# A change to a kernel

A Trainium2 kernel in raw Bass. Each change is traced through the code before it is run; then its result is given, and at the end why.

## The inputs

From the reference program:

~~~python
kernel_name = 'mk_gps_d1_gnn_r8_a03f8e'
~~~

The reference program's inputs, by name, type and shape:

~~~text
x: float32 [6250, 256]
src: int32 [106250]
dst: int32 [106250]
L0_gnn_W: float32 [256, 256]
L0_gnn_a_src: float32 [8, 32]
L0_gnn_a_dst: float32 [8, 32]
L0_mix_Wqkv: float32 [1536, 256]
L0_mix_Wout: float32 [256, 512]
L0_mix_bout: float32 [256]
L0_ffn_gate_w: float32 [256, 16]
L0_ffn_gate_b: float32 [16]
L0_ffn_w1: float32 [16, 256, 512]
L0_ffn_b1: float32 [16, 512]
L0_ffn_w2: float32 [16, 512, 256]
L0_ffn_b2: float32 [16, 256]
L0_ffn_gamma: float32 [256]
L0_ffn_beta: float32 [256]
~~~

## The kernel

This version passes the check below. Parts that the changes do not touch are left out, as marked.

~~~python
from contextlib import ExitStack, contextmanager
import numpy as np
import concourse.bass as bass
from concourse import mybir
P = 128
N, C = 6250, 256
HEADS, HD = 8, 32
MH, MD = 8, 64
INNER = MH * MD
NE = 106250
EXPERTS, FF, TOPK = 16, 512, 2
EPS = 1e-5
TILES = -(-N // P)
LAST = N - (TILES - 1) * P
ETILES = -(-NE // P)
ELAST = NE - (ETILES - 1) * P
UNROLL = 16
# ... lines 18 to 22 left out
EXT = C + 2 * HEADS
ROW = C + HEADS
STILES = (N * TOPK + EXPERTS * (P - 1)) // P
STILES += -(STILES - 2) % 8
# ... lines 27 to 33 stand in the diff
XROW = C + 1
F32, I32, U32 = mybir.dt.float32, mybir.dt.int32, mybir.dt.uint32
ALU = mybir.AluOpType
ACT = mybir.ActivationFunctionType
X = mybir.AxisListType.X
class Steps:
    def __init__(self, engine, sem):
        self.engine, self.sem, self.n, self.base = engine, sem, 0, 0
    def done(self, instruction):
        self.go(instruction)
        self.engine.wait_ge(self.sem, self.base + self.n)
    def at(self, base):
        self.base, self.n = base, 0
    def go(self, instruction):
        self.n += 1
        instruction.then_inc(self.sem, 1)
@contextmanager
def by_two(engine, start, end):
    with engine.Fori(start // 2, end // 2) as half:
        yield half * 2
# ... lines 54 to 58 left out
def each_tile(engine, body):
    def both(t0, buffers):
        for b in buffers:
            body(t0, b)
    each_pair(engine, both)
def is_last(t0):
    return isinstance(t0, int) and t0 == TILES - 1
def is_group_last(g):
    return isinstance(g, int) and g == GROUPS - 1
def starts(t0):
    return isinstance(t0, int) and t0 == 0
def spread(ap, n):
    return ap.unsqueeze(2).to_broadcast([ap.shape[0], ap.shape[1], n])
def over(ap, n):
    return ap.unsqueeze(1).to_broadcast([ap.shape[0], n, ap.shape[1]])
def build(nc, x, src, dst, gnn_W, a_src, a_dst, Wqkv, Wout, bout, gate_w, gate_b, w1, b1, w2, b2,
          gamma, beta, out):
    ctx = ExitStack()
    with ctx:
        def sb(name, shape, dt=F32):
            return ctx.enter_context(nc.sbuf_tensor(name, shape, dt))
        def sem(name):
            return ctx.enter_context(nc.semaphore(name))
        def dram(name, shape, dt=F32):
            return nc.dram_tensor(name, shape, dt).ap()
        src_rows = dram("src_rows", (ETILES, P), I32)
# ... lines 85 to 90 stand in the diff
        bank = [ctx.enter_context(nc.psum_tensor(f"bank{i}", [P, 512], F32)) for i in range(8)]
        dve_on = sem("dve_on")
        pool_on = sem("pool_on")
        ident = sb("ident", [P, P])
        iota = sb("iota", [P, P])
        ones = sb("ones", [P, P])
        below = sb("below", [P, P])
        work = sb("work", [P, TILES, EXT])
        acc = sb("acc", [P, TILES, EXT])
        stats = sb("stats", [P, TILES, 6])
        mean = sb("mean", [P, TILES])
        rstd = sb("rstd", [P, TILES])
        small = sb("small", [P, TILES])
        wext = sb("wext", [P, 2, EXT])
        wkvT = sb("wkvT", [P, 2, 2 * INNER])
# ... lines 106 to 112 stand in the diff
        big = sb("big", [P, 8192])
        def flat(t):
            return t[:, :, :].rearrange("p t c -> p (t c)")
        work_f, acc_f = flat(work), flat(acc)
        def layer_stats(dve, steps, tiles=slice(0, TILES)):
            me, mo = stats[:, tiles, 1], stats[:, tiles, 4]
            mean_, rstd_, small_ = mean[:, tiles], rstd[:, tiles], small[:, tiles]
            steps.done(dve.tensor_tensor(mean_, me, mo, ALU.subtract))
            steps.done(dve.tensor_tensor(small_, mean_, mean_, ALU.mult))
            steps.done(dve.tensor_tensor(rstd_, stats[:, tiles, 2], stats[:, tiles, 5], ALU.add))
            steps.done(dve.tensor_scalar(rstd_, rstd_, 1.0 / C, EPS, ALU.mult, ALU.add))
            steps.done(dve.scalar_tensor_tensor(rstd_, small_, 0.25, rstd_, ALU.mult, ALU.add))
            steps.done(dve.tensor_tensor(mean_, me, mo, ALU.add))
            steps.done(dve.tensor_scalar(mean_, mean_, 0.5, None, ALU.mult))
        kv_raw = big[:, 0:2048].rearrange("p (r c) -> p r c", c=C)
        wout_raw = big[:, 2048:3072].rearrange("p (r c) -> p r c", c=INNER)
        a_bc = big[:, 3072:3584].rearrange("p (a c) -> p a c", a=2)
        prod = big[:, 3584:3840]
        hmean = big[:, 3840:3872].rearrange("p (c g) -> p c g", c=2)
        with ExitStack() as stage:
            def tmp(name, shape, dt=F32):
                return stage.enter_context(nc.sbuf_tensor(name, shape, dt))
# ... lines 135 to 155 left out
            w_in = sem("w_in")
# ... lines 157 to 174 left out
            with nc.Block() as block:
                @block.sync
                def _(sp):
# ... lines 178 to 185 left out
                    for q, rows in enumerate((src_rows, dst_rows)):
                        sp.dma_start(rows[ETILES - 1:ETILES, :], last_rows[0:1, q, :]).then_inc(tail_out, 16)
# ... lines 188 to 200 left out
                @block.scalar
                def _(act):
                    act.dma_start(wext[:, :, 0:C], gnn_W.rearrange("(c p) n -> p c n", p=P)).then_inc(w_in, 16)
# ... lines 204 to 210 stand in the diff
                        act.wait_ge(su_pe, f + 1)
                        to = wkvT[:, f // 2, (f % 2) * 512:(f % 2 + 1) * 512] if f < 4 else \
                            woutT[:, 2 * (f - 4):2 * (f - 3), :].rearrange("p a c -> p (a c)")
                        act.copy(to, bank[f][:, :]).then_inc(su_act, 1)
                @block.gpsimd
                def _(pool):
# ... lines 217 to 220 left out
                    steps.done(pool.memset(ones[:, :], 1.0))
                    steps.done(pool.memset(ident[:, :], 0.0))
                    steps.done(pool.affine_select(out=ident[:, :], in_=ident[:, :], compare_op=ALU.not_equal,
                                                  fill=1.0, base=0, pattern=[[-1, P]], channel_multiplier=1))
                    steps.done(pool.affine_select(out=below[:, :], in_=ones[:, :], compare_op=ALU.is_gt,
                                                  fill=0.0, base=0, pattern=[[1, P]], channel_multiplier=-1))
                    kw = dict(allow_small_or_imprecise_dtypes=True)
                    steps.done(pool.iota(iota[:, :], pattern=[[1, P]], base=0, channel_multiplier=0, **kw))
                    steps.done(pool.iota(node0[:, :], pattern=[[P, TILES]], base=0, channel_multiplier=0, **kw))
# ... lines 230 to 232 left out
                    pool.memset(acc_f, 0.0).then_inc(su_pool, 1)
                    pool.wait_ge(tk_ready, 1)
                    for c in range(PCH):
                        at = bass.IndirectOffsetOnAxis(ap=tki[:, c:c + 1], axis=0)
                        pool.indirect_dma_start(dst_g[:, c, :], None, dst_rows, at).then_inc(dst_got, 16)
                        pool.indirect_dma_start(src_g[:, c, :], None, src_rows, at).then_inc(src_got, 16)
# ... lines 239 to 241 left out
                def _(pe):
                    pe.wait_ge(w_in, 80)
# ... lines 244 to 256 left out
                    pe.matmul(bank[6][:, 0:2 * TILES], ones[:, :], cnt[:, :], start=True, stop=True).then_inc(counts_sum, 1)
# ... lines 258 to 264 left out
                def _(dve):
# ... lines 266 to 297 left out
                    dve.wait_ge(w_in, 80)
# ... lines 299 to 305 left out
                    for c in range(2):
                        grouped = wkvT[:, c, :].rearrange("p (g d) -> p g d", d=MD)
                        steps.done(dve.tensor_reduce(hmean[:, c, :], grouped, X, ALU.add))
                        steps.done(dve.tensor_scalar(hmean[:, c, :], hmean[:, c, :], 1.0 / MD, None, ALU.mult))
                        steps.done(dve.tensor_tensor(grouped, grouped, spread(hmean[:, c, :], MD), ALU.subtract))
# ... lines 311 to 322 left out
                    steps.done(dve.tensor_copy(src_cols[:, 512:PCH * P], bank[3][:, 0:half]))
        with ExitStack() as stage:
            def tmp(name, shape, dt=F32):
# ... lines 326 to 331 stand in the diff
            var_ready = sem("var_ready")
            pj_dve = sem("pj_dve")
            xn_ready = sem("xn_ready")
# ... lines 335 to 340 left out
            with nc.Block() as block:
                @block.sync
                def _(sp):
                    for q in range(4):
                        a, z = q * XCH, (q + 1) * XCH
                        sp.dma_start(work[:, a:z, 0:C], x[a * P:z * P, :].rearrange("(t p) c -> p t c", p=P)).then_inc(x_in, 16)
                    sp.wait_ge(last_zero, 1)
                    sp.dma_start(work[0:LAST, TILES - 1, 0:C], x[(TILES - 1) * P:N, :]).then_inc(x_in, 16)
                    def keep(t0, b):
# ... lines 350 to 361 stand in the diff
                    dve.wait_ge(x_in, 80)
                    with dve.Fori(0, TILES) as t:
                        dve.bn_stats(stats[:, bass.ds(t, 1), :].rearrange("p a c -> p (a c)"),
# ... lines 365 to 372 left out
                    def norm(t0, b):
                        t = t0 + b
                        dve.wait_ge(xn_turned, t + 1)
                        dve.tensor_scalar(xn[:, b, :], work_f[:, bass.ds(t * EXT, C)], mean[:, bass.ds(t, 1)],
                                          rstd[:, bass.ds(t, 1)], ALU.subtract, ALU.mult).then_inc(xn_ready, 1)
                    each_tile(dve, norm)
                @block.tensor
                def _(pe):
                    pe.sem_inc(proj_kept, 2)
                    def turn_and_project(t0, b):
# ... lines 383 to 385 left out
                        for c in range(2):
                            r = pe.transpose(bank[b][:, c * P:(c + 1) * P], xn[:, b, c * P:(c + 1) * P], ident[:, :])
                        r.then_inc(xn_turned, 1)
                        pe.wait_ge(xnT_ready, t + 1)
                        for c in range(2):
                            r = pe.matmul(bank[2 + b][:, 0:EXT], xnT[:, b, c * P:(c + 1) * P], wext[:, c, :],
                                          start=c == 0, stop=c == 1)
                        r.then_inc(proj_done, 1)
                    each_tile(pe, turn_and_project)
                @block.scalar
                def _(act):
                    act.wait_ge(var_ready, 1)
                    act.activation(rstd[:, :], rstd[:, :], ACT.Sqrt).then_inc(sqrted, 1)
                    def move(t0, b):
                        t = t0 + b
                        act.wait_ge(xn_turned, t + 3)
                        if not starts(t0):
# ... lines 403 to 408 stand in the diff
            def tmp(name, shape, dt=F32):
                return stage.enter_context(nc.sbuf_tensor(name, shape, dt))
# ... lines 411 to 421 left out
            GROUP = 7
            with nc.Block() as block:
                @block.vector
                def _(dve):
# ... lines 426 to 433 left out
                    dve.tensor_scalar(diag[:, :], ident[0:2 * HEADS, 0:2 * HEADS], ext1[:, 0:1], None,
                                      ALU.mult).then_inc(diag_ready, 1)
                    dve.wait_ge(amax_ready, 1)
                    steps.done(dve.tensor_copy(amax[:, :], bank[1][:, 0:2 * HEADS]))
                    dve.tensor_tensor(wexp[:, :, :], alpha, over(amax[:, 0:HEADS], TILES), ALU.subtract).then_inc(wexp_in, 1)
# ... lines 439 to 441 left out
                    with dve.Fori(0, TILES) as t:
                        rows = work_f[:, bass.ds(t * EXT, C)].rearrange("p (h d) -> p h d", d=HD)
                        dve.tensor_tensor(rows, rows, spread(wexp_f[:, bass.ds(t * HEADS, HEADS)], HD),
                                          ALU.mult).then_inc(rows_ready, 1)
                @block.tensor
                def _(pe):
                    pe.wait_ge(ext_ready, 1)
                    pe.transpose(bank[0][0:2 * HEADS, 0:P], ext2[:, :], ident[:, :]).then_inc(ext_turned, 1)
# ... lines 450 to 457 left out
                def _(sp):
                    tab = table.rearrange("(t p) c -> p t c", p=P)
                    with sp.Fori(0, TILES // GROUP) as g:
                        t0 = g * GROUP
                        sp.wait_ge(rows_ready, t0 + GROUP)
                        sp.dma_start(tab[:, bass.ds(t0, GROUP), :], work[:, bass.ds(t0, GROUP), 0:ROW]).then_inc(table_out, 16)
                    sp.wait_ge(table_out, 16 * (TILES // GROUP))
        got = big[:, 0:UNROLL * ROW].rearrange("p (s c) -> p s c", c=ROW)
        with ExitStack() as stage:
            def tmp(name, shape, dt=F32):
                return stage.enter_context(nc.sbuf_tensor(name, shape, dt))
# ... lines 469 to 497 left out
            with nc.Block() as block:
# ... lines 499 to 589 left out
                def _(dve):
# ... lines 591 to 597 left out
                    def add(k, s):
                        at = dve.snap(regs[s], min_val=0, max_val=(TILES - 1) * EXT)
# ... lines 600 to 604 left out
                    def kv_var_of(r):
                        dve.wait_ge(squared, r + 1)
                        steps.done(dve.tensor_reduce(kv_var[:, :], squares[:, :].rearrange("p (g d) -> p g d", d=MD), X, ALU.add))
                        dve.tensor_scalar(kv_var[:, :], kv_var[:, :], 1.0 / MD, EPS, ALU.mult, ALU.add).then_inc(var_in, 1)
                    def scale_k(r):
# ... lines 610 to 613 left out
                        dve.tensor_tensor(k_n[:, :].rearrange("p (g d) -> p g d", d=MD),
                                          KB[:, :].rearrange("p (g d) -> p g d", d=MD), spread(k_scale[:, :], MD),
                                          ALU.mult).then_inc(k_ready, 1)
# ... lines 617 to 643 left out
                    dve.tensor_copy(mixG[:, :, :].rearrange("p a c -> p (a c)"), bank[7][:, :]).then_inc(g_moved, 1)
                    with dve.Fori(TILES, ROUNDS) as r:
                        round_(r, False)
                    dve.wait_ge(summed, PAIRS + 4)
        with ExitStack() as stage2:
# ... lines 649 to 655 left out
            with ExitStack() as stage:
                def tmp(name, shape, dt=F32):
                    return stage.enter_context(nc.sbuf_tensor(name, shape, dt))
                cut = [0]
                def part_of_big(n, pattern, **kw):
                    a, cut[0] = cut[0], cut[0] + n
                    return big[:, a:cut[0]].rearrange(pattern, **kw)
                x_t = part_of_big(G * C, "p (i c) -> p i c", i=G)
# ... lines 664 to 670 stand in the diff
                stat = tmp("stat", [P, G, 6])
                mv = tmp("mv", [P, G, 2])
                rs = tmp("rs", [P, G])
                row2 = tmp("row2", [P, G, C])
                row2T = tmp("row2T", [P, 2, C])
                logits = tmp("logits", [P, G, EXPERTS])
# ... lines 677 to 691 left out
                js_in = sem("js_in")
                x_got = [sem(f"x_got{i}") for i in range(G)]
                jn_dve, ch_dve = sem("jn_dve"), sem("ch_dve")
                b1_turned, b1_kept = sem("b1_turned"), sem("b1_kept")
                preset = sem("preset")
                mixed = sem("mixed")
                x1_ready = sem("x1_ready")
                var2_ready, sqrt2 = sem("var2_ready"), sem("sqrt2")
                row2_ready, row2_turned, row2T_ready = sem("row2_ready"), sem("row2_turned"), sem("row2T_ready")
                gated, logits_read = sem("gated"), sem("logits_read")
# ... lines 702 to 706 left out
                def before(i):
                    return 1 if i == 0 else 2
                with nc.Block() as block:
# ... lines 710 to 716 stand in the diff
                        def load(g):
                            for i in range(G):
# ... lines 719 to 728 stand in the diff
                            load(g)
                        load(GROUPS - 1)
                        sp.wait_ge(js_in, 80)
                    @block.tensor
                    def _(pe):
# ... lines 734 to 736 left out
                        pe.wait_ge(js_in, 80)
                        pe.transpose(bank[7][:, 0:EXPERTS * FC], b1_raw[:, :], ident[0:EXPERTS * FC, 0:EXPERTS * FC]).then_inc(b1_turned, 1)
                        def mix(g, i):
                            t, b = g * G + i, i % 2
# ... lines 741 to 749 stand in the diff
                            pe.wait_ge(row2T_ready, t + 3 - before(i))
                            for c in range(2):
                                m = pe.transpose(bank[2 + b][:, c * P:(c + 1) * P], row2[:, i, c * P:(c + 1) * P], ident[:, :])
                            m.then_inc(row2_turned, 1)
                        def gates(g, i):
                            t, b = g * G + i, i % 2
                            out_ = bank[4][:, i * EXPERTS:(i + 1) * EXPERTS]
                            if i == 0:
# ... lines 758 to 765 stand in the diff
                            for i in range(G):
                                m = pe.matmul(bank[6][:, (i + 1) * EXPERTS:P].rearrange("p (i e) -> p i e", e=EXPERTS), ones[:, :],
                                              over(both[:, i, :], G - i), start=False, stop=i == G - 1)
                            m.then_inc(ranked, 1)
                        def group(g, more):
                            for i in range(G):
                                turn(g, i)
                                if more:
# ... lines 774 to 780 left out
                        with pe.Fori(0, GROUPS - 1) as g:
                            group(g, True)
                        group(GROUPS - 1, False)
                    @block.scalar
                    def _(act):
                        act.wait_ge(b1_turned, 1)
                        act.copy(b1T[:, :], bank[7][:, 0:EXPERTS * FC]).then_inc(b1_kept, 1)
                        def root(g):
                            act.wait_ge(var2_ready, g + 1)
                            act.activation(rs[:, :], rs[:, :], ACT.Sqrt).then_inc(sqrt2, 1)
                        def stage_(g, places):
                            for i in places:
# ... lines 793 to 796 left out
                                act.copy(work_f[:, bass.ds((g * G + i) * EXT, C)], row2[:, i, :]).then_inc(staged, 1)
                        def group(g, more):
                            for i in range(G):
                                act.wait_ge(row2_turned, g * G + i + 1)
                                act.copy(row2T[:, i % 2, :], bank[2 + i % 2][:, 0:C]).then_inc(row2T_ready, 1)
# ... lines 802 to 813 left out
                    def _(pool):
# ... lines 815 to 818 left out
                        pool.iota(dest[:, :, :], pattern=[[2 * P, G], [1, 2]], base=0, channel_multiplier=2, **kw).then_inc(preset, 1)
                        def send(g):
                            pool.wait_ge(meta_ready, g + 1)
                            for i in range(G):
                                pool.wait_ge(staged, g * G + i + 1)
                                pool.sem_inc(pool_on, 1)
                                for q in range(2):
                                    pool.indirect_dma_start(slots_x, bass.IndirectOffsetOnAxis(ap=slot[:, q, i:i + 1], axis=0),
                                                            stage_x[:, i, q, :], None, bounds_check=SLOTS - 1,
                                                            oob_is_err=False).then_inc(sent[i], 16)
                        with pool.Fori(0, GROUPS) as g:
                            send(g)
                        for i in range(G):
                            pool.wait_ge(sent[i], 32 * GROUPS)
                    @block.vector
                    def _(dve):
                        steps = Steps(dve, jn_dve)
# ... lines 836 to 838 left out
                        steps.done(dve.tensor_scalar(valid[:, :], node[:, :], float(LAST), None, ALU.is_lt))
                        steps.done(dve.tensor_scalar(beyond[:, :], node[:, :], float(LAST), float(SLOTS), ALU.is_ge, ALU.mult))
                        rsum_f = rsum[:, :, :].rearrange("p t h -> p (t h)")
# ... lines 842 to 850 stand in the diff
                                    rows = acc_f[:, bass.ds(t * EXT, C)]
# ... lines 852 to 867 stand in the diff
                        def stats_of(g, i):
                            t = g * G + i
                            dve.wait_ge(x1_ready, t + 3)
                            dve.sem_inc(dve_on, 1)
                            steps.go(dve.bn_stats(stat[:, i, :], acc_f[:, bass.ds(t * EXT, C)]))
                        chosen = Steps(dve, ch_dve)
                        SPREAD, CHOICE = G + 1, 2 * G + 22
                        def spread_of(g):
                            if starts(g):
# ... lines 877 to 883 stand in the diff
                            dve.wait_ge(ch_dve, chosen.base + chosen.n)
                            chosen.done(dve.tensor_scalar(rs[:, :], mv[:, :, 1], EPS, None, ALU.add))
                            dve.sem_inc(var2_ready, 1)
                        def invert(g):
                            dve.wait_ge(sqrt2, g + 1)
                            dve.sem_inc(dve_on, 1)
                            chosen.done(dve.reciprocal(rs[:, :], rs[:, :]))
                        def choose(g):
# ... lines 892 to 898 stand in the diff
                            dve.wait_ge(ch_dve, chosen.base + chosen.n)
                            dve.sem_inc(dve_on, 1)
                            for i in range(G):
                                chosen.go(dve.max_index(top8i[:, i, :], top8[:, i, :], logits[:, i, :]))
                            chosen.go(dve.tensor_copy(duo[:, :, :], top8[:, :, 0:2].rearrange("p i q -> p q i")))
                            dve.wait_ge(ch_dve, chosen.base + chosen.n)
                            chosen.go(dve.tensor_copy(topf[:, :, :], top8i[:, :, 0:2].rearrange("p i q -> p q i")))
                            chosen.done(dve.tensor_tensor(gap[:, :], duo[:, 1, :], duo[:, 0, :], ALU.subtract))
                            dve.sem_inc(e_in, 1)
                            for q in range(2):
                                chosen.go(dve.tensor_tensor(one[:, q, :, :], over(iota[:, 0:EXPERTS], G), spread(topf[:, q, :], EXPERTS), ALU.is_equal))
                            dve.wait_ge(ch_dve, chosen.base + chosen.n)
                            if last_group:
                                for q in range(2):
                                    dve.tensor_scalar(one[:, q, G - 1, :], one[:, q, G - 1, :], valid[:, 0:1], None, ALU.mult).then_inc(masked, 1)
                                dve.wait_ge(masked, 2)
                            chosen.done(dve.tensor_tensor(both[:, 0:G, :], one[:, 0, :, :], one[:, 1, :, :], ALU.add))
# ... lines 916 to 960 left out
            with ExitStack() as stage:
                def tmp(name, shape, dt=F32):
                    return stage.enter_context(nc.sbuf_tensor(name, shape, dt))
# ... lines 964 to 980 left out
                with nc.Block() as block:
                    @block.gpsimd
                    def _(pool):
                        kw = dict(allow_small_or_imprecise_dtypes=True)
                        pool.memset(fill[:, 0:C], 0.0)
                        pool.memset(fill[:, C:XROW], float(2 * TILES * P)).then_inc(fill_set, 1)
                        pool.iota(scol[:, :], pattern=[[1, STILES]], base=0, channel_multiplier=0, **kw)
                        pool.iota(region0[:, :], pattern=[[REGION, EXPERTS]], base=0, channel_multiplier=0, **kw).then_inc(rt_set, 1)
                    @block.sync
                    def _(sp):
                        regs = [sp.alloc_register(f"fill{e}") for e in range(EXPERTS)]
                        sp.wait_ge(fill_set, 1)
                        sp.dma_start(slots_x[NULL_ROW:SLOTS, :], fill[:, :]).then_inc(filled, 16)
                        sp.wait_ge(fill_at_set, 1)
                        sp.load(regs, fill_at[0:1, :])
                        for e in range(EXPERTS):
                            at = sp.snap(regs[e], min_val=0, max_val=NULL_ROW - P)
                            sp.dma_start(slots_x[bass.ds(at, P), :], fill[:, :]).then_inc(filled, 16)
                        sp.wait_ge(filled, 16 * (EXPERTS + 1))
                    @block.scalar
                    def _(act):
                        act.dma_start(b2_bc[:, :], b2.rearrange("e c -> (e c)").partition_broadcast(P)).then_inc(b2_in, 16)
                        act.wait_ge(b2_in, 16)
                    @block.vector
                    def _(dve):
# ... lines 1006 to 1015 left out
                        steps.done(dve.scalar_tensor_tensor(shift[:, :], shift[:, :], float(P), region0[:, :], ALU.mult, ALU.add))
                        steps.done(dve.tensor_tensor(ecmp[:, :, :], over(eend[:, :], STILES), spread(scol[:, :], EXPERTS), ALU.is_le))
# ... lines 1018 to 1021 left out
                        steps.done(dve.tensor_tensor(plan[:, 2:STILES, 2], expert[:, 2:STILES], expert[:, 0:STILES - 2], ALU.not_equal))
                        steps.done(dve.tensor_scalar(real[:, :], eidx[:, :], float(EXPERTS), None, ALU.is_lt))
                        steps.done(dve.tensor_tensor(ecmp[:, :, :], over(iota[0:1, 0:EXPERTS], STILES), spread(eidx[:, :], EXPERTS), ALU.is_equal))
                        steps.done(dve.tensor_tensor(ecmp[:, :, :], ecmp[:, :, :], over(shift[:, :], STILES), ALU.mult))
                        steps.done(dve.tensor_reduce(srow[:, :], ecmp[:, :, :], X, ALU.add))
                        steps.done(dve.scalar_tensor_tensor(srow[:, :], scol[:, :], float(P), srow[:, :], ALU.mult, ALU.add))
                        steps.done(dve.tensor_scalar(srow[:, :], srow[:, :], -float(NULL_ROW), None, ALU.add))
                        steps.done(dve.tensor_tensor(srow[:, :], srow[:, :], real[:, :], ALU.mult))
                        steps.done(dve.tensor_scalar(plan[:, :, 0], srow[:, :], float(NULL_ROW), None, ALU.add))
                        steps.done(dve.memset(plan[:, :, 3], 0))
            with ExitStack() as stage:
                def tmp(name, shape, dt=F32):
                    return stage.enter_context(nc.sbuf_tensor(name, shape, dt))
# ... lines 1035 to 1047 stand in the diff
                y_out = [sem(f"y_out{b}") for b in range(2)]
                x1_shifted = sem("x1_shifted")
                with nc.Block() as block:
                    @block.sync
# ... lines 1052 to 1062 stand in the diff
                            other = sp.snap(regs[1], min_val=0, max_val=1)
                            sp.wait_ge(h_done, s + 1)
                            sp.dma_start(w1_s[:, b, :, :], w1[bass.ds(e, 1), :, :].rearrange("a (c p) f -> p (a c) f", p=P),
                                         cond=other).then_inc(w1_got[b], 16)
# ... lines 1067 to 1127 stand in the diff
                        def relu(s0, b):
                            s = s0 + b
                            act.load(e_reg, plan[0:1, bass.ds(s, 1), 1:2].rearrange("p a q -> p (a q)"))
# ... lines 1131 to 1137 left out
                        with by_two(act, 0, STILES) as s0:
                            relu(s0, 0)
                            relu(s0, 1)
                    @block.vector
                    def _(dve):
                        e_reg = dve.alloc_register("expert_dve")
# ... lines 1144 to 1150 stand in the diff
                            e = dve.snap(e_reg, min_val=0, max_val=EXPERTS - 1)
                            dve.wait_ge(y_done, s + 3)
                            if not (isinstance(s, int) and s < 2):
                                dve.wait_ge(y_out[b], 8 * (s - b))
                            dve.tensor_tensor(res[:, b, :], bank[4 + b][:, 0:C], b2_bc[:, bass.ds(e * C, C)], ALU.add).then_inc(y_ready, 1)
# ... lines 1156 to 1162 left out
                        with dve.Fori(1, (STILES - 2) // 8) as h:
                            eight(h * 8)
                        move_out(STILES - 2, 0, 0)
                        move_out(STILES - 1, 1, 1)
                    @block.gpsimd
                    def _(pool):
# ... lines 1169 to 1173 left out
                        def shift_x1(t):
                            rows = acc_f[:, bass.ds(t * EXT, C)]
                            pool.tensor_tensor(rows, rows, beta_bc[:, :], ALU.add).then_inc(x1_shifted, 1)
# ... lines 1177 to 1188 left out
                        for b in range(2):
                            pool.wait_ge(y_out[b], 8 * STILES)
            with ExitStack() as stage:
# ... lines 1192 to 1200 left out
                with nc.Block() as block:
                    @block.sync
                    def _(sp):
                        def load(g):
# ... lines 1205 to 1208 left out
                            if full < G:
                                sp.dma_start(y_got[0:LAST, g % 2, full, :, :], moe_t[TILES - 1, 0:LAST, :, :]).then_inc(y_in[g % 2], 16)
                        def store(g):
# ... lines 1212 to 1215 left out
                            if full < G:
                                sp.dma_start(out[(TILES - 1) * P:N, :], work[0:LAST, TILES - 1, 0:C]).then_inc(o_out, 16)
# ... lines 1218 to 1222 left out
                        sp.wait_ge(o_out, 16 * (GROUPS + 1))
                    @block.scalar
                    def _(act):
                        with act.Fori(0, GROUPS) as g:
# ... lines 1227 to 1230 left out
                            for i in range(G):
                                rows = work_f[:, bass.ds((g * G + i) * EXT, C)]
# ... lines 1233 to 1235 left out
                    def _(pool):
                        with pool.Fori(0, GROUPS) as g:
                            for i in range(G):
                                rows = work_f[:, bass.ds((g * G + i) * EXT, C)]
                                pool.wait_ge(scaled, g * G + i + 1)
                                pool.tensor_tensor(rows, rows, gamma_bc[:, :], ALU.mult).then_inc(stretched, 1)
                    @block.vector
                    def _(dve):
# ... lines 1244 to 1247 left out
                        def sums(g, b):
                            steps.at(g * STEPS)
                            dve.wait_ge(y_in[b], 8 * (g - b) + 16 + (16 if is_group_last(g) else 0))
                            for q in range(2):
                                for i in range(G):
                                    rows = work_f[:, bass.ds((g * G + i) * EXT, C)]
                                    steps.go(dve.scalar_tensor_tensor(rows, y_got[:, b, i, q, :], share_f[:, bass.ds(g * G + i + q * TILES, 1)],
                                                                      rows, ALU.mult, ALU.add))
                                dve.wait_ge(cb_dve, steps.base + steps.n)
# ... lines 1257 to 1261 left out
                            dve.wait_ge(cb_dve, steps.base + steps.n)
# ... lines 1263 to 1271 left out
                        def final(g):
                            for i in range(G):
                                t = g * G + i
                                rows = work_f[:, bass.ds(t * EXT, C)]
                                dve.wait_ge(stretched, t + 1)
                                dve.tensor_tensor(rows, rows, acc_f[:, bass.ds(t * EXT, C)], ALU.add).then_inc(o_ready, 1)
# ... lines 1278 to 1304 left out
~~~

## The check

Each version is built for the chip and then run in the instruction-level simulator with its race detector on. The run must end, and the outputs must be finite and agree with the reference within bounds. A version can fail by a data race, a semaphore race, a deadlock, NaN or inf, wrong values, a read of memory that it has not written, or a refusal by the build. The simulator fills memory that was never written with NaN and refuses most reads of bytes that still belong to an earlier tile.

## Change 1, to the kernel above

~~~diff
--- before.py
+++ after.py
@@ -27,7 +27,7 @@
 FC = FF // P
 G = 7
 GROUPS = TILES // G
-assert GROUPS * G == TILES and (TILES - 1) % 4 == 0
+assert GROUPS * G == TILES and (TILES - 1) % 4 == 0 and STILES % 4 == 2
 REGION = (TILES + 1) * P
 NULL_ROW = EXPERTS * REGION
 SLOTS = NULL_ROW + P
@@ -85,6 +85,7 @@
         dst_rows = dram("dst_rows", (ETILES, P), I32)
         pair_acc_d = dram("pair_acc_d", (PCH * P,), I32)
         xnT_d = dram("xnT_d", (TILES, P, C))
+        xb_d = dram("xb_d", (TILES * P, C))
         table = dram("table", (TILES * P, ROW))
         slots_x = dram("slots_x", (SLOTS, XROW))
         moe_d = dram("moe_d", (2 * TILES * P, C))
@@ -106,7 +107,7 @@
         wq = sb("wq", [P, 4, C])
         woutT = sb("woutT", [P, 4, C])
         mixG = sb("mixG", [P, 2, C])
-        bout_row = sb("bout_row", [1, C])
+        bout_bc = sb("bout_bc", [P, C])
         src_cols = sb("src_cols", [P, PCH * P], I32)
         dst_cols = sb("dst_cols", [P, PCH * P + 2])
         pair_acc = sb("pair_acc", [1, PCH * P], I32)
@@ -204,7 +205,7 @@
                     act.dma_start(kv_raw, Wqkv[INNER:3 * INNER, :].rearrange("(r p) c -> p r c", p=P)).then_inc(w_in, 16)
                     act.dma_start(wout_raw, Wout.rearrange("(r p) c -> p r c", p=P)).then_inc(w_in, 16)
                     act.dma_start(wq[:, :, :], Wqkv[0:INNER, :].rearrange("(r p) c -> p r c", p=P)).then_inc(w_in, 16)
-                    act.dma_start(bout_row[:, :], bout.rearrange("(a c) -> a c", a=1)).then_inc(w_in, 16)
+                    act.dma_start(bout_bc[:, :], bout.partition_broadcast(P)).then_inc(w_in, 16)
                     for q, a in enumerate((a_src, a_dst)):
                         act.dma_start(a_bc[:, q, :], a.rearrange("h d -> (h d)").partition_broadcast(P)).then_inc(bc_in, 16)
                     for f in range(6):
@@ -326,6 +327,9 @@
                 return stage.enter_context(nc.sbuf_tensor(name, shape, dt))
             xn = tmp("xn", [P, 2, C])
             xnT = tmp("xnT", [P, 2, C])
+            xb = tmp("xb", [P, 2, C])
+            xb_ready = sem("xb_ready")
+            xb_out = [sem(f"xb_out{b}") for b in range(2)]
             x_in = sem("x_in")
             last_zero = sem("last_zero")
             sqrted = sem("sqrted")
@@ -350,12 +354,23 @@
                         sp.wait_ge(xnT_ready, t0 + b + 1)
                         sp.dma_start(xnT_d[bass.ds(t0 + b, 1), :, :].rearrange("a p c -> p (a c)"),
                                      xnT[:, b, :]).then_inc(xnT_kept[b], 16)
+                        sp.wait_ge(xb_ready, t0 + b + 1)
+                        sp.dma_start(xb_d[bass.ds((t0 + b) * P, P), :], xb[:, b, :]).then_inc(xb_out[b], 16)
                     each_tile(sp, keep)
                     sp.wait_ge(xnT_kept[0], 16 * (TILES // 2 + 1))
                     sp.wait_ge(xnT_kept[1], 16 * (TILES // 2))
+                    sp.wait_ge(xb_out[0], 16 * (TILES // 2 + 1))
+                    sp.wait_ge(xb_out[1], 16 * (TILES // 2))
                 @block.gpsimd
                 def _(pool):
                     pool.memset(work[:, TILES - 1, :], 0.0).then_inc(last_zero, 1)
+                    pool.wait_ge(x_in, 80)
+                    def add_bout(t0, b):
+                        t = t0 + b
+                        if not starts(t0):
+                            pool.wait_ge(xb_out[b], 8 * t0)
+                        pool.tensor_tensor(xb[:, b, :], work_f[:, bass.ds(t * EXT, C)], bout_bc[:, :], ALU.add).then_inc(xb_ready, 1)
+                    each_tile(pool, add_bout)
                 @block.vector
                 def _(dve):
                     steps = Steps(dve, pj_dve)
@@ -403,6 +418,7 @@
                             act.wait_ge(xnT_kept[b], 8 * t0)
                         act.copy(xnT[:, b, :], bank[b][:, 0:C]).then_inc(xnT_ready, 1)
                         act.wait_ge(proj_done, t + 1)
+                        act.wait_ge(xb_ready, t + 1)
                         act.copy(work_f[:, bass.ds(t * EXT, EXT)], bank[2 + b][:, 0:EXT]).then_inc(proj_kept, 1)
                     each_tile(act, move)
         with ExitStack() as stage:
@@ -664,7 +680,7 @@
                 xnT_t = part_of_big(G * C, "p (i c) -> p i c", i=G)
                 stage_x = part_of_big(G * 2 * XROW, "p (i q c) -> p i q c", i=G, q=2)
                 gate = tmp("gate", [P, 2, EXPERTS])
-                gate_b_row = tmp("gate_b_row", [1, EXPERTS])
+                gate_b_bc = tmp("gate_b_bc", [P, EXPERTS])
                 b1_raw = tmp("b1_raw", [EXPERTS * FC, P])
                 rsum = tmp("rsum", [P, TILES, HEADS])
                 gat = tmp("gat", [P, 2, C])
@@ -710,7 +726,7 @@
                     @block.sync
                     def _(sp):
                         sp.dma_start(gate[:, :, :], gate_w.rearrange("(c p) e -> p c e", p=P)).then_inc(js_in, 16)
-                        sp.dma_start(gate_b_row[:, :], gate_b.rearrange("(a c) -> a c", a=1)).then_inc(js_in, 16)
+                        sp.dma_start(gate_b_bc[:, :], gate_b.partition_broadcast(P)).then_inc(js_in, 16)
                         sp.dma_start(b1_raw[:, :], b1.rearrange("e (f p) -> (e f) p", p=P)).then_inc(js_in, 16)
                         sp.dma_start(gamma_bc[:, :], gamma.partition_broadcast(P)).then_inc(js_in, 16)
                         sp.dma_start(beta_bc[:, :], beta.partition_broadcast(P)).then_inc(js_in, 16)
@@ -719,10 +735,7 @@
                                 t = g * G + i
                                 if not starts(g):
                                     sp.wait_ge(x1_ready, t - G + 3)
-                                if is_group_last(g) and i == G - 1:
-                                    sp.dma_start(x_t[0:LAST, i, :], x[t * P:N, :]).then_inc(x_got[i], 16)
-                                else:
-                                    sp.dma_start(x_t[:, i, :], x[bass.ds(t * P, P), :]).then_inc(x_got[i], 16)
+                                sp.dma_start(x_t[:, i, :], xb_d[bass.ds(t * P, P), :]).then_inc(x_got[i], 16)
                                 sp.dma_start(xnT_t[:, i, :], xnT_d[bass.ds(t, 1), :, :].rearrange("a p c -> p (a c)")).then_inc(x_got[i], 16)
                         load(0)
                         with sp.Fori(1, GROUPS - 1) as g:
@@ -741,9 +754,8 @@
                             pe.wait_ge(x_got[i], 32 * g + 32)
                             pe.wait_ge(x1_ready, t + 3 - before(i))
                             for c in range(2):
-                                pe.matmul(bank[b][:, 0:C], xnT_t[:, i, c * P:(c + 1) * P], mixG[:, c, :], start=c == 0, stop=False)
-                            pe.matmul(bank[b][:, 0:C], ones[0:1, :], bout_row[:, :], start=False, stop=False)
-                            pe.matmul(bank[b][:, 0:C], ident[:, :], x_t[:, i, :], start=False, stop=True).then_inc(mixed, 1)
+                                m = pe.matmul(bank[b][:, 0:C], xnT_t[:, i, c * P:(c + 1) * P], mixG[:, c, :], start=c == 0, stop=c == 1)
+                            m.then_inc(mixed, 1)
                         def turn(g, i):
                             t, b = g * G + i, i % 2
                             pe.wait_ge(row2_ready, t + 1)
@@ -758,8 +770,8 @@
                                 pe.wait_ge(logits_read, g + 1)
                             pe.wait_ge(row2T_ready, t + 3)
                             for c in range(2):
-                                pe.matmul(out_, row2T[:, b, c * P:(c + 1) * P], gate[:, c, :], start=c == 0, stop=False)
-                            pe.matmul(out_, ones[0:1, :], gate_b_row[:, :], start=False, stop=True).then_inc(gated, 1)
+                                m = pe.matmul(out_, row2T[:, b, c * P:(c + 1) * P], gate[:, c, :], start=c == 0, stop=c == 1)
+                            m.then_inc(gated, 1)
                         def rank(g):
                             pe.wait_ge(both_ready, g + 1)
                             pe.matmul(bank[6][:, 0:P], below[:, :], both[:, :, :].rearrange("p i e -> p (i e)"), start=True, stop=False)
@@ -842,9 +854,15 @@
                         first = steps.n
                         def sweep(g, join):
                             if join is not None:
-                                steps.at(first + join * 2 * G)
+                                steps.at(first + join * 3 * G)
                             if g is not None and not starts(g):
                                 dve.wait_ge(staged, g * G)
+                            def normed(i):
+                                if g is not None and i < G:
+                                    dve.tensor_scalar(row2[:, i, :], acc_f[:, bass.ds((g * G + i) * EXT, C)], mv[:, i, 0:1],
+                                                      rs[:, i:i + 1], ALU.subtract, ALU.mult).then_inc(row2_ready, 1)
+                            normed(0)
+                            normed(1)
                             for i in range(G):
                                 if join is not None:
                                     t, b = join * G + i, i % 2
@@ -852,16 +870,14 @@
                                     steps.go(dve.tensor_tensor(gat[:, b, :].rearrange("p (h d) -> p h d", d=HD),
                                                                rows.rearrange("p (h d) -> p h d", d=HD),
                                                                spread(rsum_f[:, bass.ds(t * HEADS, HEADS)], HD), ALU.mult))
-                                if g is not None:
-                                    dve.tensor_scalar(row2[:, i, :], acc_f[:, bass.ds((g * G + i) * EXT, C)], mv[:, i, 0:1],
-                                                      rs[:, i:i + 1], ALU.subtract, ALU.mult).then_inc(row2_ready, 1)
+                                normed(i + 2)
                                 if join is not None:
                                     if i > 0:
                                         stats_of(join, i - 1)
-                                        dve.wait_ge(jn_dve, steps.base + 2 * i + 1)
-                                    else:
-                                        dve.wait_ge(jn_dve, steps.base + 1)
+                                    dve.wait_ge(jn_dve, steps.base + (3 * i + 1))
+                                    steps.go(dve.tensor_tensor(gat[:, b, :], gat[:, b, :], x_t[:, i, :], ALU.add))
                                     dve.wait_ge(mixed, t + 1)
+                                    dve.wait_ge(jn_dve, steps.base + (3 * i + 2))
                                     dve.tensor_tensor(rows, gat[:, b, :], bank[b][:, 0:C], ALU.add).then_inc(x1_ready, 1)
                             if join is not None:
                                 stats_of(join, G - 1)
@@ -877,7 +893,7 @@
                                 chosen.at(0)
                             else:
                                 chosen.at(g * (SPREAD + 1) + (g - 1) * CHOICE)
-                            dve.wait_ge(jn_dve, first + (g + 1) * 2 * G)
+                            dve.wait_ge(jn_dve, first + (g + 1) * 3 * G)
                             dve.sem_inc(dve_on, 1)
                             for i in range(G):
                                 chosen.go(dve.bn_aggr(mv[:, i, :], stat[:, i, :]))
@@ -892,7 +908,8 @@
                             last_group = is_group_last(g)
                             chosen.at((GROUPS if last_group else g + 2) * (SPREAD + 1) + g * CHOICE - (0 if last_group else 1))
                             dve.wait_ge(gated, (g + 1) * G)
-                            chosen.done(dve.tensor_copy(logits[:, :, :].rearrange("p i e -> p (i e)"), bank[4][:, 0:G * EXPERTS]))
+                            chosen.done(dve.tensor_tensor(logits[:, :, :], bank[4][:, 0:G * EXPERTS].rearrange("p (i e) -> p i e", e=EXPERTS),
+                                                          over(gate_b_bc[:, :], G), ALU.add))
                             dve.sem_inc(logits_read, 1)
                             for i in range(G):
                                 chosen.go(dve.max(top8[:, i, :], logits[:, i, :]))
@@ -1035,13 +1052,13 @@
                 w1_s = big[:, 0:2048].rearrange("p (b c f) -> p b c f", b=2, c=2)
                 w2_s = big[:, 2048:4096].rearrange("p (b c f) -> p b c f", b=2, c=4)
                 hid = big[:, 4096:5120].rearrange("p (b f s) -> p b f s", b=2, f=4)
-                in_s = big[:, 5120:5120 + 2 * XROW].rearrange("p (b c) -> p b c", b=2)
-                inT = big[:, 5636:6148].rearrange("p (b c) -> p b c", b=2)
-                res = big[:, 6148:6660].rearrange("p (b c) -> p b c", b=2)
+                inT = big[:, 5120:5632].rearrange("p (b c) -> p b c", b=2)
+                res = big[:, 5632:6144].rearrange("p (b c) -> p b c", b=2)
+                in_s = big[:, 6144:6144 + 4 * XROW].rearrange("p (m c) -> p m c", m=4)
                 goal = tmp("goal", [P, 8, 1], I32)
                 w1_got = [sem(f"w1_got{b}") for b in range(2)]
                 w2_got = [sem(f"w2_got{b}") for b in range(2)]
-                in_got = [sem(f"in_got{b}") for b in range(2)]
+                in_got = [sem(f"in_got{m}") for m in range(4)]
                 in_turned, inT_ready = sem("in_turned"), sem("inT_ready")
                 h_done, h_ready = sem("h_done"), sem("h_ready")
                 y_done, y_ready = sem("y_done"), sem("y_ready")
@@ -1052,11 +1069,12 @@
                     def _(sp):
                         r_reg = sp.alloc_register("row_sp")
                         regs = [sp.alloc_register(f"plan_sp{q}") for q in range(2)]
-                        def rows(s, b):
+                        def rows(s, m):
                             sp.load(r_reg, plan[0:1, bass.ds(s, 1), 0:1].rearrange("p a q -> p (a q)"))
                             r = sp.snap(r_reg, min_val=0, max_val=NULL_ROW)
-                            sp.wait_ge(inT_ready, s + 1)
-                            sp.dma_start(in_s[:, b, :], slots_x[bass.ds(r, P), :]).then_inc(in_got[b], 16)
+                            if not (isinstance(s, int) and s < 4):
+                                sp.wait_ge(inT_ready, s - 1)
+                            sp.dma_start(in_s[:, m, :], slots_x[bass.ds(r, P), :]).then_inc(in_got[m], 16)
                         def weights(s, b):
                             sp.load(regs, plan[0:1, bass.ds(s, 1), 1:3].rearrange("p a q -> p (a q)"))
                             e = sp.snap(regs[0], min_val=0, max_val=EXPERTS - 1)
@@ -1067,61 +1085,65 @@
                             sp.wait_ge(y_done, s + 1)
                             sp.dma_start(w2_s[:, b, :, :], w2[bass.ds(e, 1), :, :].rearrange("a (c p) f -> p (a c) f", p=P),
                                          cond=other).then_inc(w2_got[b], 16)
-                        rows(0, 0)
-                        rows(1, 1)
+                        for s in range(4):
+                            rows(s, s)
                         weights(0, 0)
-                        with by_two(sp, 0, STILES - 2) as s:
-                            rows(s + 2, 0)
-                            weights(s + 1, 1)
-                            rows(s + 3, 1)
-                            weights(s + 2, 0)
-                        weights(STILES - 1, 1)
+                        def step(s, i):
+                            rows(s + i + 4, i)
+                            weights(s + i + 1, (i + 1) % 2)
+                        with sp.Fori(0, STILES // 4 - 1) as h:
+                            for i in range(4):
+                                step(h * 4, i)
+                        for s in range(STILES // 4 * 4 - 4, STILES - 1):
+                            if s + 4 < STILES:
+                                rows(s + 4, s % 4)
+                            weights(s + 1, (s + 1) % 2)
                     @block.tensor
                     def _(pe):
                         pe.sem_inc(inT_ready, 2)
                         pe.sem_inc(h_done, 2)
                         pe.sem_inc(y_done, 2)
                         pe.sem_inc(y_ready, 2)
-                        def turn(s, b, got):
-                            pe.wait_ge(in_got[b], got)
+                        def turn(s, i):
+                            pe.wait_ge(in_got[i % 4], 4 * (s - i) + 16 * (i // 4 + 1))
+                            b = i % 2
                             for c in range(2):
-                                m = pe.transpose(bank[b][:, c * P:(c + 1) * P], in_s[:, b, c * P:(c + 1) * P], ident[:, :])
+                                m = pe.transpose(bank[b][:, c * P:(c + 1) * P], in_s[:, i % 4, c * P:(c + 1) * P], ident[:, :])
                             m.then_inc(in_turned, 1)
-                        def hidden(s, b, got):
+                        def hidden(s, i):
+                            b = i % 2
                             pe.wait_ge(inT_ready, s + 3)
-                            pe.wait_ge(w1_got[b], got)
+                            pe.wait_ge(w1_got[b], 8 * (s - b) + 16)
                             for f in range(FC):
                                 for c in range(2):
                                     m = pe.matmul(bank[2 + b][:, f * P:(f + 1) * P], w1_s[:, b, c, f * P:(f + 1) * P],
                                                   inT[:, b, c * P:(c + 1) * P], start=c == 0, stop=c == 1)
                             m.then_inc(h_done, 1)
-                        def down(s, b, got):
+                        def down(s, i):
+                            b = i % 2
                             pe.wait_ge(h_ready, s + 1)
-                            pe.wait_ge(w2_got[b], got)
+                            pe.wait_ge(w2_got[b], 8 * (s - b) + 16)
                             pe.wait_ge(y_ready, s + 1)
                             for f in range(FC):
                                 m = pe.matmul(bank[4 + b][:, 0:C], hid[:, b, f, :], w2_s[:, b, f, :], start=f == 0, stop=f == FC - 1)
                             m.then_inc(y_done, 1)
-                        turn(0, 0, 16)
-                        turn(1, 1, 16)
-                        hidden(0, 0, 16)
-                        turn(2, 0, 32)
-                        hidden(1, 1, 16)
-                        turn(3, 1, 32)
-                        down(0, 0, 16)
-                        def two(s, more):
-                            hidden(s, 0, 8 * s + 16)
-                            if more:
-                                turn(s + 2, 0, 8 * s + 32)
-                            down(s - 1, 1, 8 * s)
-                            hidden(s + 1, 1, 8 * s + 16)
-                            if more:
-                                turn(s + 3, 1, 8 * s + 32)
-                            down(s, 0, 8 * s + 16)
-                        with by_two(pe, 2, STILES - 2) as s:
-                            two(s, True)
-                        two(STILES - 2, False)
-                        down(STILES - 1, 1, 8 * STILES)
+                        def step(s0, i):
+                            s = s0 + i
+                            hidden(s, i)
+                            if not (isinstance(s, int) and s >= STILES - 2):
+                                turn(s + 2, i + 2)
+                            if not (isinstance(s, int) and s == 0):
+                                down(s - 1, i + 3 if i == 0 else i - 1)
+                        turn(0, 0)
+                        turn(1, 1)
+                        for i in range(4):
+                            step(0, i)
+                        with pe.Fori(1, STILES // 4) as h:
+                            for i in range(4):
+                                step(h * 4, i)
+                        for i in range(STILES % 4):
+                            step(STILES - STILES % 4, i)
+                        down(STILES - 1, 1)
                     @block.scalar
                     def _(act):
                         e_reg = act.alloc_register("expert_act")
@@ -1144,7 +1166,7 @@
                         def move_in(s, b, m):
                             dve.wait_ge(in_turned, s + 1)
                             dve.wait_ge(h_done, s + 1)
-                            dve.tensor_copy(goal[:, m, :], in_s[:, b, C:XROW])
+                            dve.tensor_copy(goal[:, m, :], in_s[:, m % 4, C:XROW])
                             dve.tensor_copy(inT[:, b, :], bank[b][:, 0:C]).then_inc(inT_ready, 1)
                         def move_out(s, b, m):
                             dve.load(e_reg, plan[0:1, bass.ds(s, 1), 1:2].rearrange("p a q -> p (a q)"))
~~~

### Trace

1. Hunks in order.
- Assert gains `STILES % 4 == 2`.
- New DRAM tensor `xb_d` [6272, 256].
- `bout_row` [1,C] becomes `bout_bc` [P,C]; its DMA on `w_in` broadcasts.
- Projection stage: `xb` [P,2,C], `xb_ready`, `xb_out[0..1]`. SP stores `xb`, Pool writes it from `work_f` and `bout_bc`, ACT waits on `xb_ready`.
- `gate_b_row` becomes `gate_b_bc` [P,16], still on `js_in`.
- `load` reads `xb_d` into `x_t` for every tile.
- `mix` loses two matmuls, one of them the read of `x_t`; `gates` loses one.
- `sweep`: 3 steps a tile on `jn_dve`, `normed` moved two places ahead, new add of `x_t` into `gat`.
- `spread_of` waits on `jn_dve` with 3·G; `choose` adds the bias to what it reads from `bank[4]`.
- Expert stage: `in_s` has four slots, four `in_got`, SP and PE loops unrolled by four, `goal` reads `in_s[:, m % 4]`.

2. Constants. TILES = 49, LAST = 106, GROUPS = 7. STILES = (12500 + 2032)//128 = 113; -(111) % 8 = 1, so 114, and 114 % 4 = 2. The assert holds. `big`: `inT` 5120–5632, `res` 5632–6144, `in_s` 6144–7172 (4·257 = 1028), below 8192 and disjoint.

3. Space. A [1,C] tile reserves its bytes on all partitions, so `bout_bc` and `gate_b_bc` cost nothing more. `xb` adds 2 KiB in one stage; the total cannot be formed from the printed lines.

4. `add_bout` inputs. Pool waits `x_in` ≥ 80: four chunks and the tail, five DMAs. The tail follows `last_zero`, so rows 106–127 of tile 48 are zero and `xb` holds `bout` there, finite. `bout_bc` is one of five ACT DMAs on `w_in`, awaited at 80 in the earlier block. All three operands are fp32 in SBUF, legal for GpSimd.

5. Can ACT overwrite `work` tile t before Pool reads it? `act.wait_ge(xb_ready, t + 1)` stands before the copy, and Pool's add for tile t raises `xb_ready` to t+1. Ordered.

6. `xb` reuse. Tile 2 (t0 = 2, b = 0) waits `xb_out[0]` ≥ 16, the store of tile 0; tile 48 waits 384 = 24 stores. The final waits 400 and 384 match 25 and 24 stores. A cycle? SP for tile t needs `xnT_ready` t+1 (ACT) and `xb_ready` t+1 (Pool); Pool needs only SP's store of t−2; ACT at t needs Pool at t. Every arrow points to an earlier tile or a later stage, so nothing hangs. `xb_d` is complete before the block ends.

7. `jn_dve` counts, join j, base = first + 21j. i = 0: mult is step 1, wait base+1, add is step 2, wait base+2. i = 1: mult 3, `stats_of(0)` 4, wait base+4, add 5, wait base+5. i = 6: mult 18, stats 19, add 20; the closing `stats_of` is 21 = 3·G. The waits 3i+1 and 3i+2 name these steps, and `spread_of` waits first + 21(g+1). `rows` is overwritten only after the mult that read it.

8. Does DVE read `x_t[:, i, :]` before its DMA lands? In the passing code the only reader was `pe.matmul(..., ident[:, :], x_t[:, i, :], ...)`, behind `pe.wait_ge(x_got[i], 32 * g + 32)`. The new reader is
`steps.go(dve.tensor_tensor(gat[:, b, :], gat[:, b, :], x_t[:, i, :], ALU.add))`,
and it stands before `dve.wait_ge(mixed, t + 1)`. No DVE line waits on `x_got`. The hunk shows the sweep loop whole between the mult and the `x_t` add: `normed`, `stats_of`, and a wait on `jn_dve`.
- Join 0, i = 0: `sweep` is called with `join` = 0; the waits before the add are on DVE's own `jn_dve`. Nothing from PE or SP has been awaited in the printed lines. SP issues `x_t[:, 0, :]` after five `js_in` DMAs.
- i = 1: DVE has seen `mixed` ≥ 1, which is PE after `x_got[0]` ≥ 32. `stats_of` waits `x1_ready`, raised by DVE. `x_got[1]` is another semaphore and is not covered.
- Middle, join 3, i = 0 (t = 21): SP issues the load after `x1_ready` ≥ 17. DVE has seen `mixed` ≥ 21, covering tile 20 and `x_got[6]`. The wait `staged` ≥ g·G comes from ACT copies of `row2` of an earlier group.
- Last, t = 48: DVE has seen `mixed` ≥ 48, not 49.
DVE lines 836–838 and the callers of `sweep` (916–960) are left out. The Trainium skill, "DMA: Bandwidth & Descriptors", states that only the full completion count of a DMA means its data has landed, and that completion is not in order per issuing engine. So even `js_in` ≥ 80 or the `x_got` of an earlier place would say nothing of this load. The DMA write of `x_t[:, i, :]` and the DVE read have no order between them. These bytes of `big` were written in earlier stages (`got`, weights), so the stale read would be finite data, and the first report is the unordered pair.

9. Reverse direction on `x_t`. SP reloads place i after `x1_ready` ≥ t−G+3, raised by the final add of tile t−G, which waits base+3i+2, the `x_t` add. That side is closed.

10. `normed` ahead. All `row2` writes for g follow `dve.wait_ge(staged, g * G)`, as they did before; `row2_ready` still rises 0..6 in order, since `normed(7)` and `normed(8)` are skipped by `i < G`. It reads `acc` tiles of group g while the join writes group `join`.

11. `choose`. One PSUM input and one SBUF input, legal for VectorE; the step count is unchanged. `gate_b_bc` arrives on `js_in`, which PE awaits at 80 before `gated`. Each `gates` group opens with `start=True` and closes before the next one clears bits in `bank[4]`.

12. Expert stage, SP. `rows(s)` for s ≥ 4 waits `inT_ready` ≥ s−1; with the preset 2 that is `move_in` 0..s−4 done, the last user of the slot. The loop (h 0..26) loads rows 4..111 and weights 1..108; the tail (s 108..112) loads rows 112, 113 and weights 109..113. Complete.

13. Expert stage, PE. `turn(s0+i+2, i+2)` waits 4·s0 + 16·((i+2)//4+1): tile 2 waits 16, tile 4 waits `in_got[0]` 32, tile 113 (s0 = 108) waits 432+32 = 464 = 29 loads. `down(s−1, 3)` has b = 1 and waits 8(s−2)+16 = 8s, the old value; `down(113, 1)` waits 912 = 8·114. The callers of `move_in` are left out; `goal` has eight places, and m % 4 equals s % 4 if m = s % 8. A hang? `rows(4)` needs `move_in(0)`, which needs `turn(0)` and the preset `h_done`; both come without further SP work.

14. Weighing. Counts, banks, operands and loop bounds close in steps 2–7 and 9–13. Step 8 stays open: the read of `x_t` moved from PE to DVE and was placed ahead of `dve.wait_ge(mixed, t + 1)`, the one line that would carry `x_got[i]` to DVE. The missing order holds on every schedule and begins at tile 0 of the join stage, before the expert stage runs. The 2 KiB growth is a small risk at build. The forecast is a data race between the `xb_d` load into `x_t` and the DVE add.

Verdict before the run: it fails with a data race (chance of passing: 6 in 100).

### Result

The version failed with a data race.

~~~text
RaceCondition: Single-core race (core 0)
READ(big) without proper synchronization with prior op WRITE(big) that updates x_got0 to 16, but this READ only waited on x_got0 >= 0. The prior op is SDMA packets on HWDGE queue of SP (qSPDynamicHW) engines 0,1,2,3,4,5,6,7,8,9,10,11,12,13,14,15 (#174 on engine 0).
Prior Instruction I-1907 :  SP DMACopy out=[dt.float32@big_set:[[8192, 128], [1, 256]]] in=[dt.float32@xb_d_set:[[256, 128], [1, 256]]] queue=qSPDynamicHW mode=Copy oob_is_err=True cce_op=AluOpType.bypass single_packet=False ant_dge_precooked=True  update:S[x_got0]+=16
Current Instruction I-2605 : DVE TensorTensor wait:S[jn_dve]>=5 out=[dt.float32@gat_set:[[512, 128], [1, 256]]] in=[dt.float32@gat_set:[[512, 128], [1, 256]], dt.float32@big_set:[[8192, 128], [1, 256]]] op=AluOpType.add  update:S[jn_dve]++1
~~~

## Trying a fix

Step 8 found this: the READ(big) is the new `x_t` add on DVE, held only by `jn_dve`, and the WRITE is SP's `xb_d` load raising `x_got0` to 16. A repair must order place i's load before the add; waiting on `x_got[i]` there keeps the add ahead of `mixed`.

~~~diff
--- before.py
+++ after.py
@@ -875,4 +875,5 @@
                                     if i > 0:
                                         stats_of(join, i - 1)
+                                    dve.wait_ge(x_got[i], 32 * join + 32)
                                     dve.wait_ge(jn_dve, steps.base + (3 * i + 1))
                                     steps.go(dve.tensor_tensor(gat[:, b, :], gat[:, b, :], x_t[:, i, :], ALU.add))
~~~

Each group adds 32 to `x_got[i]`, so 32 * join + 32 covers both loads of place i, as in PE's wait. The next load there waits for `x1_ready` from this tile's final add, so later increments are ordered after the new wait. SP needs only earlier tiles, so no cycle forms. No `jn_dve` count moves. The remaining risk is a second fault in the later stages, which the failing run had not reached. Chance of passing: 89 in 100.

The patched version passed the check.

The passing run confirms that the added wait closes the fault; the patched version was not run on a chip. It cures: the DVE add now follows the data it reads, and every hunk of the change stays. `x_got[i]` also counts the `xnT_t` load, which the add does not read, so the add waits for that load too. The printed lines show no other DVE read of `x_t` to mend.

## Why change 1 failed

The rule that decides the case is in the Trainium skill, "DMA: Bandwidth & Descriptors": only a DMA's full completion count means that its data has landed. Before the change the reader of `x_t` was a matmul behind `pe.wait_ge(x_got[i], 32 * g + 32)`. Two loads share that semaphore, so a count of 16 could be made up in part by increments of the `xnT_t` load.

On a chip the add could read old bytes of `big` whenever the load lands late (not run).

The trace in hindsight. Step 8 decided it, and placed the first unordered pair at join 0, `i` = 0. It rested partly on left-out DVE lines; the message settles that they carry no order from `x_got0`. Step 6 says "a later stage" where each need within a tile points to an earlier one; its conclusion stands. Step 6 assumed the unprinted `each_pair`, step 13 assumed m = s % 8 from unprinted callers of `move_in`, and step 3 left the space sum open. The patched version differs from the failing one by one wait, so its pass shows that the build fits and bears out those counts in the simulator.

To carry over. When the read of a DMA-loaded buffer moves from one engine to another, check that a wait on that load's semaphore, direct or carried through another engine's semaphore, stands before the new read. Where two loads that may be in flight together share the semaphore, the wait must count both.
